# A change to a kernel

A Trainium2 kernel in raw Bass for eight cores. Each change is traced through the code before it is run; then its result is given, and at the end why.

## The inputs

From the reference program:

~~~python
kernel_name = 'mk_adaln_d1_jaxref_r4_36fe0e'
_drawn_inputs = setup_inputs
def setup_inputs(seed: int=0):
    np.random.seed(seed)
    _w = jnp.asarray
    def _L0_attn_setup():
        import jax, jax.numpy as jnp
        import numpy as np
        B, S, H_DIM = (2, 512, 512)
        N_HEADS, D_HEAD = (16, 128)
        key = jax.random.key(seed)
        k1, k2, k3 = jax.random.split(key, 3)
        x = jax.random.normal(k1, (B, S, H_DIM), dtype=jnp.float32)
        w_qkv = jax.random.normal(k2, (H_DIM, 3 * N_HEADS * D_HEAD), dtype=jnp.float32) * 0.02
        w_o = jax.random.normal(k3, (N_HEADS * D_HEAD, H_DIM), dtype=jnp.float32) * 0.02
        return {'x': x, 'w_qkv': w_qkv, 'w_o': w_o}
    _L0_attn_in = _L0_attn_setup()
    def _L0_ffn_setup():
        import jax, jax.numpy as jnp
        import numpy as np
        DIM = 512
        HID = 1408
        ZERO_POINT = 128.0
        def _qlinear(x, wq, scale):
            W = (wq.astype(jnp.float32) - ZERO_POINT) * scale[:, None]
            return jnp.einsum('bsd,hd->bsh', x, W)
        key = jax.random.key(seed)
        ks = jax.random.split(key, 7)
        B, S = (4, 512)
        sg = jax.random.uniform(ks[1], (HID,)) * (0.02 / np.sqrt(DIM)) + 0.0001
        su = jax.random.uniform(ks[3], (HID,)) * (0.02 / np.sqrt(DIM)) + 0.0001
        sd = jax.random.uniform(ks[5], (DIM,)) * (0.02 / np.sqrt(HID)) + 0.0001
        return {'x': jax.random.normal(ks[0], (B, S, DIM), dtype=jnp.float32), 'wq_gate': jax.random.randint(ks[2], (HID, DIM), 0, 64, dtype=jnp.int32), 's_gate': sg, 'wq_up': jax.random.randint(ks[4], (HID, DIM), 0, 64, dtype=jnp.int32), 's_up': su, 'wq_down': jax.random.randint(ks[6], (DIM, HID), 0, 64, dtype=jnp.int32), 's_down': sd}
    _L0_ffn_in = _L0_ffn_setup()
    _L0_c = _w((lambda *s: np.random.randn(*s).astype(np.float32) * 0.05)(8, 512))
    _L0_wmod = _w((lambda *s: np.random.randn(*s).astype(np.float32) * 0.05)(512, 6 * 512) * 512 ** (-0.5))
    _d = {'L0_attn_x': _L0_attn_in['x'], 'L0_attn_w_qkv': _L0_attn_in['w_qkv'], 'L0_attn_w_o': _L0_attn_in['w_o'], 'L0_ffn_wq_gate': _L0_ffn_in['wq_gate'], 'L0_ffn_s_gate': _L0_ffn_in['s_gate'], 'L0_ffn_wq_up': _L0_ffn_in['wq_up'], 'L0_ffn_s_up': _L0_ffn_in['s_up'], 'L0_ffn_wq_down': _L0_ffn_in['wq_down'], 'L0_ffn_s_down': _L0_ffn_in['s_down'], 'L0_c': _L0_c, 'L0_wmod': _L0_wmod}
    _x0 = _d['L0_attn_x']
    _d['L0_attn_x'] = jax.random.normal(jax.random.fold_in(jax.random.key(seed), 1), (8, 512, 512), dtype=_x0.dtype)
    del _x0
    return _d
def setup_inputs(seed=0):
    import zlib
    import numpy as np
    out = dict(_drawn_inputs(seed))
    spreads = {}
    factors = {'L0_ffn_s_gate': 8.0, 'L0_ffn_s_up': 8.0, 'L0_ffn_s_down': 8.0}
    for name, (base, spread) in spreads.items():
        noise = np.random.default_rng([zlib.crc32(name.encode()), seed]).standard_normal(out[name].shape)
        drawn = base * np.exp(spread * noise) if base else spread * noise
        out[name] = jnp.asarray(drawn.astype(out[name].dtype))
    for name, factor in factors.items():
        out[name] = (out[name] * factor).astype(out[name].dtype)
    return out
~~~

## The kernel

This version passes the check below. Parts that the changes do not touch are left out, as marked.

~~~python
import concourse.bass as bass
from concourse import mybir
from contextlib import ExitStack
B, S, D = 8, 512, 512
HEADS, DH = 16, 128
HID = 1408
P = 128
KT = D // P
ST = S // P
HT = HID // P
HALF = S // 2
GROUP = 4
SLOTS = 2 * GROUP
LAST = HEADS - 1
RAW = 4
SPARE = 2
WO_RAW = 3
ZERO_POINT = 128.0
EPS = 1e-5
NARROW = 2.0 ** 24
SCALE = float(DH) ** -0.5
RSQRT_SEED = float(0x5F1FFFF9)
RSQRT_A, RSQRT_B = 0.703952253, 2.38924456
HALLEY = 0.375 * RSQRT_A
WARM_UP = 44
SPREAD = 96
HI, LO = 0, 1
SHIFT, SCALE1 = 0, 1
DVE_COLS = (1, 2, 3)
ROW_GA, ROW_SB, ROW_CB, ROW_GB = range(4)
GATE_A, GATE_B = 0, 1
BANK_K, BANK_QV, BANK_E, BANK_SUM = 4, 5, 6, 7
BANK_WIDE = 4
BANK_PART = 4
AHEAD = 4
PIECES = [(t, slice(0, D)) for t in range(ST - 1)] + [(ST - 1, slice(0, D // 2)), (ST - 1, slice(D // 2, D))]
POOL_ADDS, DVE_ADDS = (0, 3), (1, 2, 4)
SP_STORES, ACT_STORES = (0, 2, 4), (1, 3)
WO_IN_UNIT = {2: [0, 1], 3: [2, 3], **{u: [u] for u in range(4, LAST - 1)}, LAST - 1: [LAST - 1, LAST]}
PART_UNIT = {ROW_GA: -1, ROW_SB: 5, ROW_CB: 7, ROW_GB: 9}
PART_OF = {u: r for r, u in PART_UNIT.items()}
PROJECTED = LAST - 1 - GROUP
FOLD_FROM = 1
F = P // 2
FIRST_CHECK = 4
FIRST_LOAD = 2
CHECKED = [HT - 1 - c for c in range(HT)]
def adaln_block(nc, x, wqkv, wo, wffn, scale_gate, scale_up, scale_down, c, wmod_cols, wmod_rows, out):
    f32, f32r, i32 = mybir.dt.float32, mybir.dt.float32r, mybir.dt.int32
    ALU, ACT, AX = mybir.AluOpType, mybir.ActivationFunctionType, mybir.AxisListType
    ctx = ExitStack()
    with ctx:
        def sb(name, shape, dt):
            return ctx.enter_context(nc.sbuf_tensor(name, shape, dt))
        def sem(name):
            return ctx.enter_context(nc.semaphore(name))
        def as_f32(ap):
            return ap.bitcast(f32)
# ... lines 59 to 80 left out
        ones = sb("ones", [P, 1], f32)
# ... lines 82 to 84 left out
        cS = sb("cS", [P, KT], f32)
# ... lines 86 to 107 left out
        part, gate_sign = silu[:, 0, :], silu[:, 1, :]
        cols_part = {k: gate_sign[:, n * P:(n + 1) * P] for n, k in enumerate(DVE_COLS)}
        raw = w_int[:, :].rearrange("p (r n) -> p r n", r=RAW)
        spare = wqkv_raw[:, :, :, :, :].rearrange("p b a k n -> p b (a k n)").bitcast(i32)
        staged = as_f32(w_int[:, :])
        cols_in = staged[:, 0:2 * KT * D].rearrange("p (k j a m) -> p k j a m", k=KT, j=KT, a=2)
        row_in = [staged[:, 2 * KT * D:3 * KT * D].rearrange("p (j n) -> p j n", j=KT), hF, hF, hF]
        ps = [ctx.enter_context(nc.psum_tensor(f"bank{i}", [P, 512], f32)) for i in range(8)]
        upper = prob[0:F, 0, :]
        d_c, d_scale = sem("d_c"), sem("d_scale")
        d_x = [sem(f"d_x{t}") for t in range(ST)]
        d_cols = [sem(f"d_cols{k}") for k in range(KT)]
        d_row = [sem(f"d_row{r}") for r in range(4)]
        d_wqk = [sem(f"d_wqk{i}") for i in range(2)]
        d_wv = [sem(f"d_wv{i}") for i in range(2)]
        d_w0 = [sem(f"d_w0_{a}") for a in "qkv"]
        d_wo = [sem(f"d_wo{i}") for i in range(WO_RAW)]
        d_int = [sem(f"d_int{i}") for i in range(RAW)]
        d_spare = [sem(f"d_spare{i}") for i in range(SPARE)]
        d_out = [sem(f"d_out{n}") for n in range(len(PIECES))]
        s_const, s_ones, s_cs = sem("s_const"), sem("s_ones"), sem("s_cs")
        s_colpart, s_cols, s_mod1 = sem("s_colpart"), sem("s_cols"), sem("s_mod1")
        s_part, s_parthi, s_partlo, s_row, s_guard, s_rowdone = (sem("s_part"), sem("s_parthi"), sem("s_partlo"),
                                                                 sem("s_row"), sem("s_guard"), sem("s_rowdone"))
        s_chain, s_xn, s_shift, s_xn_act = sem("s_chain"), sem("s_xn"), sem("s_shift"), sem("s_xn_act")
        s_xT, s_hF, s_hhi = sem("s_xT"), sem("s_hF"), sem("s_hhi")
        s_hlo_dve, s_hlo_pool = sem("s_hlo_dve"), sem("s_hlo_pool")
        s_wqkhi, s_wqklo, s_wvhi, s_wvlo = sem("s_wqkhi"), sem("s_wqklo"), sem("s_wvhi"), sem("s_wvlo")
        s_w0hi = sem("s_w0hi")
        s_wogate, s_wohi, s_wolo = sem("s_wogate"), sem("s_wohi"), sem("s_wolo")
        s_q, s_k, s_v = sem("s_q"), sem("s_k"), sem("s_v")
        s_qhi, s_qlo, s_khi, s_klo = sem("s_qhi"), sem("s_qlo"), sem("s_khi"), sem("s_klo")
        s_score, s_max, s_prob, s_inv = sem("s_score"), sem("s_max"), sem("s_prob"), sem("s_inv")
        s_psum, s_sumhi, s_sumlo, s_sum = sem("s_psum"), sem("s_sumhi"), sem("s_sumlo"), sem("s_sum")
        s_upper, s_fold = sem("s_upper"), sem("s_fold")
        s_vraw, s_vsum, s_vhi, s_vlo = sem("s_vraw"), sem("s_vsum"), sem("s_vhi"), sem("s_vlo")
        s_e, s_acc, s_before = sem("s_e"), sem("s_acc"), sem("s_before")
        s_square, s_wide, s_widemm, s_wide_count = sem("s_square"), sem("s_wide"), sem("s_widemm"), sem("s_wide_count")
        s_guhi, s_gulo, s_dhi, s_dlo = sem("s_guhi"), sem("s_gulo"), sem("s_dhi"), sem("s_dlo")
        s_gate, s_up, s_silu, s_hid, s_hidhi, s_hidlo = (sem("s_gate"), sem("s_up"), sem("s_silu"), sem("s_hid"),
                                                         sem("s_hidhi"), sem("s_hidlo"))
        s_down, s_total, s_gated = sem("s_down"), sem("s_total"), sem("s_gated")
        s_fin_dve, s_fin_pool = sem("s_fin_dve"), sem("s_fin_pool")
# ... lines 151 to 153 left out
        DVE_LO = [(0, 1, 2, 3), (0, 3), (0, 2, 3)]
        POOL_LO = [[k for k in range(KT) if k not in ks] for ks in DVE_LO]
        def item(which, k):
            return KT * which + k
        def int_loads(tile):
            return sum(1 for t in CHECKED if t % RAW == tile % RAW)
        def ffn_raw(t):
            slot = t if t < RAW + SPARE else t - RAW - SPARE
            return raw[:, slot, :] if slot < RAW else spare[:, slot - RAW, :]
        def wait_ffn_raw(engine, t):
            if t < RAW:
                engine.wait_ge(d_int[t], 16 * int_loads(t))
            elif t < RAW + SPARE:
                engine.wait_ge(d_spare[t - RAW], 16)
            elif t < 2 * RAW + SPARE:
                engine.wait_ge(d_int[t - RAW - SPARE], 16 * (int_loads(t - RAW - SPARE) + 1))
            else:
                engine.wait_ge(d_spare[t - 2 * RAW - SPARE], 32)
        def store(engine, n):
            t, cols = PIECES[n]
            if n in POOL_ADDS:
                engine.wait_ge(s_fin_pool, POOL_ADDS.index(n) + 1)
            else:
                engine.wait_ge(s_fin_dve, DVE_ADDS.index(n) + 1)
            engine.dma_start(out_v[t, :, cols], res[:, t, cols]).then_inc(d_out[n], 16)
        def e_done(group):
            return ST * (group + 1)
        def ffn_weights(t, part_, p):
            if t % AHEAD < 2:
                return w_hl[:, t % AHEAD, p, part_ * D:(part_ + 1) * D]
            if t % AHEAD == 2:
                return (q_hl, k_hl, sum_hl)[part_][:, p, :]
            return wo_hl[:, part_, p, :]
        def probs(u, j):
            return prob[:, j, :] if u == LAST and j < 2 else ps[j][:, :]
        def folds(u):
            return FOLD_FROM <= u < LAST
        def bank_cols(k):
            return 6 + k % 2
        def bank_v(h):
            return BANK_QV if h else BANK_E
        def gate_bank(t):
            return 2 * (t - 2) if t in (2, 3) else 4 + t % 2
        def up_bank(t):
            return 2 * (t - 2) + 1 if t in (2, 3) else 6 + t % 2
        def banks_before(t):
            return t - 4 if t < 6 else t - 2
        def transposed(half, k):
            if half == 0:
                return ps[k // 2][:, k % 2 * HALF:(k % 2 + 1) * HALF]
            return ps[4 + k][:, HALF:S]
        @block.sync
        def _(sp):
            def load_w0(a):
                sp.dma_start(wqkv_raw[:, 0, a, :, :], wqkv[0, :, a, :, :]).then_inc(d_w0[a], 16)
            def load_wqk(h):
                if h >= 2:
                    sp.wait_ge(s_wqklo, 2 * (h - 1))
                sp.dma_start(wqkv_raw[:, h % 2, 0:2, :, :], wqkv[h, :, 0:2, :, :]).then_inc(d_wqk[h % 2], 16)
            def load_wv(h):
                if h >= 2:
                    sp.wait_ge(s_wvlo, h - 1)
                sp.dma_start(wqkv_raw[:, h % 2, 2, :, :], wqkv[h, :, 2, :, :]).then_inc(d_wv[h % 2], 16)
            def load_wo(h):
                sp.dma_start(wo_raw[:, h % WO_RAW, :], wo[h * DH:(h + 1) * DH, :]).then_inc(d_wo[h % WO_RAW], 16)
            def load_int(tile):
                sp.dma_start(raw[:, tile % RAW, :], wffn[tile, :, :]).then_inc(d_int[tile % RAW], 16)
            def load_row(r):
                sp.dma_start(row_in[r][:, :, :], wmod_rows[r, :, :, :]).then_inc(d_row[r], 16)
            for t in range(ST):
                sp.dma_start(res[:, t, :], x_v[t, :, :]).then_inc(d_x[t], 16)
            for k in range(KT):
                sp.dma_start(cols_in[:, k, :, :, :], wmod_cols[k, :, :, :, :]).then_inc(d_cols[k], 16)
                if k == 2:
                    load_w0(0)
# ... lines 229 to 242 left out
            for u in range(HEADS):
# ... lines 244 to 255 left out
                if n == 0:
                    sp.wait_ge(s_cols, KT)
                    sp.wait_ge(s_part, KT)
                if RAW <= n < HT:
# ... lines 260 to 281 left out
        def _(pool):
            pool.memset(ones[:, :], 1.0).then_inc(s_const, 1)
            pool.memset(neg_zero[:, :], -ZERO_POINT).then_inc(s_const, 1)
            pool.memset(shift_scale0[:, SHIFT:SHIFT + 1], 0.0).then_inc(s_const, 1)
            pool.memset(shift_scale0[:, SCALE1:SCALE1 + 1], 1.0).then_inc(s_const, 1)
            pool.memset(ident[:, :], 0.0).then_inc(s_const, 1)
            pool.wait_ge(s_const, 5)
            pool.affine_select(out=ident[:, :], in_=ident[:, :], compare_op=ALU.not_equal, fill=1.0, base=0,
                               pattern=[[-1, P]], channel_multiplier=1).then_inc(s_const, 1)
            def split_part(h, a):
                cols = slice(a * D, (a + 1) * D)
                return pool.tensor_tensor(w_hl[:, h % 2, LO, cols],
                                          wqkv_raw[:, h % 2, a, :, :].rearrange("p k n -> p (k n)"),
                                          as_f32(w_hl[:, h % 2, HI, cols]), ALU.subtract)
            def split_wqk(h, parts=(0, 1)):
                for a in parts:
                    pool.wait_ge(s_wqkhi, 2 * h - 1)
                    split_part(h, a).then_inc(s_wqklo, 1)
            def split_wv(h):
                pool.wait_ge(s_wvhi, h + 1)
                split_part(h, 2).then_inc(s_wvlo, 1)
            def gate_wo(h):
                pool.wait_ge(s_rowdone, 1)
                pool.wait_ge(d_wo[h % WO_RAW], 16 * (h // WO_RAW + 1))
                pool.tensor_tensor(wo_raw[:, h % WO_RAW, :], wo_raw[:, h % WO_RAW, :], gates[:, GATE_A, :], ALU.mult).then_inc(s_wogate, 1)
            def split_wo(h):
                pool.wait_ge(s_wohi, h + 1)
                pool.tensor_tensor(wo_hl[:, h % SLOTS, LO, :], wo_raw[:, h % WO_RAW, :], as_f32(wo_hl[:, h % SLOTS, HI, :]),
                                   ALU.subtract).then_inc(s_wolo, 1)
            def v_lo(u):
                pool.wait_ge(s_vhi, u + 1)
                pool.tensor_tensor(v_hl[:, u % SLOTS, LO, :], v_sum[:, :], as_f32(v_hl[:, u % SLOTS, HI, :]),
                                   ALU.subtract).then_inc(s_vlo, 1)
            def split_h(which, cols):
                for k in POOL_LO[which]:
                    pool.wait_ge(s_hhi, item(which, k) + 1)
                    pool.tensor_tensor(hT_hl[:, LO, k, cols], hF[:, k, cols], as_f32(hT_hl[:, HI, k, cols]),
                                       ALU.subtract).then_inc(s_hlo_pool, 1)
            for a in range(2):
                pool.wait_ge(d_w0[a], 16)
                pool.tensor_copy(w_hl[:, 0, HI, a * D:(a + 1) * D],
                                 wqkv_raw[:, 0, a, :, :].rearrange("p k n -> p (k n)")).then_inc(s_w0hi, 1)
                pool.wait_ge(s_w0hi, a + 1)
                split_part(0, a).then_inc(s_wqklo, 1)
            split_wv(0)
            split_wqk(1)
            for u in range(LAST):
                if u + 2 < HEADS:
                    split_wqk(u + 2)
                if u:
                    v_lo(u - 1)
                heads = WO_IN_UNIT.get(u, [])
                for h in heads:
                    gate_wo(h)
                if u + 1 < HEADS:
                    split_wv(u + 1)
                if not folds(u):
                    pool.wait_ge(s_sumhi, u + 1)
                    pool.tensor_tensor(sum_hl[:, LO, :], prob_sum[:, :], as_f32(sum_hl[:, HI, :]), ALU.subtract).then_inc(s_sumlo, 1)
                for h in heads:
                    split_wo(h)
# ... lines 343 to 345 left out
            for n in POOL_ADDS:
                t, cols = PIECES[n]
                pool.wait_ge(s_gated, n + 1)
                pool.tensor_tensor(res[:, t, cols], res[:, t, cols], down[:, t, cols], ALU.add).then_inc(s_fin_pool, 1)
        @block.scalar
        def _(act):
            act.dma_start(cT[:, :], c).then_inc(d_c, 16)
            act.preload_act_table(ACT.Silu)
            act.wait_ge(d_c, 16)
            act.activation(cS[:, :], cT[:, :], ACT.Silu).then_inc(s_cs, 1)
            act.preload_act_table(ACT.Exp)
            act.wait_ge(s_const, 6)
            act.activation(ones_r[:, :], ident[:, :], ACT.Copy, scale=0.0, bias=1.0).then_inc(s_ones, 1)
            def wv_hi0():
                act.wait_ge(d_w0[2], 16)
                act.activation(w_hl[:, 0, HI, 2 * D:3 * D], wqkv_raw[:, 0, 2, :, :].rearrange("p k n -> p (k n)"),
                               ACT.Copy).then_inc(s_wvhi, 1)
            def wqk_hi(h):
                act.wait_ge(d_wqk[h % 2], 16 * ((h + 1) // 2))
                if h >= 2:
                    act.wait_ge(s_k, h - 1)
                act.activation(w_hl[:, h % 2, HI, 0:2 * D],
                               wqkv_raw[:, h % 2, 0:2, :, :].rearrange("p a k n -> p (a k n)"), ACT.Copy).then_inc(s_wqkhi, 2)
            def wv_hi(h):
                act.wait_ge(d_wv[h % 2], 16 * ((h + 1) // 2))
                if h >= 2:
                    act.wait_ge(s_v, h - 1)
                act.activation(w_hl[:, h % 2, HI, 2 * D:3 * D],
                               wqkv_raw[:, h % 2, 2, :, :].rearrange("p k n -> p (k n)"), ACT.Copy).then_inc(s_wvhi, 1)
            def wo_hi(h):
                act.wait_ge(s_wogate, h + 1)
                if h >= SLOTS:
                    act.wait_ge(s_e, e_done(h // GROUP - 2))
                act.activation(wo_hl[:, h % SLOTS, HI, :], wo_raw[:, h % WO_RAW, :], ACT.Copy).then_inc(s_wohi, 1)
            def q_hi(h):
                act.wait_ge(s_q, h + 1)
                act.activation(q_hl[:, HI, :], ps[BANK_QV][:, :], ACT.Copy, scale=SCALE).then_inc(s_qhi, 1)
            def k_hi(h):
                act.wait_ge(s_k, h + 1)
                act.activation(k_hl[:, HI, :], ps[BANK_K][:, :], ACT.Copy).then_inc(s_khi, 1)
            def exps(u):
                if u:
                    act.wait_ge(s_psum, u)
                if u == LAST:
                    act.wait_ge(s_fold, LAST - FOLD_FROM)
                for j in range(ST):
                    act.wait_ge(s_max, ST * u + j + 1)
                    act.activation(probs(u, j), ps[j][:, :], ACT.Exp, bias=neg_max[:, j:j + 1],
                                   accum_out=row_sum[:, j:j + 1]).then_inc(s_prob, 1)
            def upper_half(u):
                act.wait_ge(s_psum, u + 1)
                if u > FOLD_FROM:
                    act.wait_ge(s_fold, u - FOLD_FROM)
                act.activation(upper, ps[ST - 1][F:P, :], ACT.Copy).then_inc(s_upper, 1)
            def sum_hi(u):
                if u:
                    act.wait_ge(s_sum, u)
                if folds(u):
                    act.wait_ge(s_fold, u - FOLD_FROM + 1)
                    act.activation(sum_hl[0:F, HI, :], ps[ST - 1][0:F, :], ACT.Copy).then_inc(s_sumhi, 1)
                else:
                    act.wait_ge(s_psum, u + 1)
                    act.activation(sum_hl[:, HI, :], prob_sum[:, :], ACT.Copy).then_inc(s_sumhi, 1)
            def v_copy(u):
                act.wait_ge(s_v, u + 1)
                if u:
                    act.wait_ge(s_vsum, u)
                act.activation(v_raw[:, :], ps[bank_v(u)][:, :], ACT.Copy).then_inc(s_vraw, 1)
            def v_hi(u):
                act.wait_ge(s_vsum, u + 1)
                if u >= SLOTS:
                    act.wait_ge(s_e, e_done(u // GROUP - 2))
                act.activation(v_hl[:, u % SLOTS, HI, :], v_sum[:, :], ACT.Copy).then_inc(s_vhi, 1)
            def part_hi(n):
                act.wait_ge(s_part, KT * ((ROW_GA, ROW_GB)[n] + 1))
                act.activation(part_hl[:, HI, :], part, ACT.Copy).then_inc(s_parthi, 1)
            def square(n):
                tile = CHECKED[n]
                loads = sum(1 for t in CHECKED[:n + 1] if t % RAW == tile % RAW)
                act.wait_ge(d_int[tile % RAW], 16 * loads)
                keep = tile < RAW
                if keep:
                    act.wait_ge(s_part, 4 * KT)
                act.activation(squared if keep else as_f32(raw[:, tile % RAW, :]), raw[:, tile % RAW, :], ACT.Square,
                               bias=neg_zero[:, :], accum_out=squares[:, n:n + 1]).then_inc(s_square, 1)
            def modulate(k, cols, in_, shift, scale):
                act.activation(hF[:, k, cols], in_, ACT.Identity, scale=scale, bias=shift).then_inc(s_hF, 1)
            def modulate_half(half):
                cols = slice(half * HALF, (half + 1) * HALF)
                for k in range(KT):
                    act.wait_ge(s_xT, KT + 2 * half + k // 2 + 1)
                    modulate(k, cols, transposed(half, k), mod2[:, SHIFT, k:k + 1], mod2[:, SCALE1, k:k + 1])
            def gate_up_weights(t):
# ... lines 439 to 454 left out
            def down_weights(t):
                if t >= AHEAD:
                    act.wait_ge(s_down, t - AHEAD + 1)
                elif t == 2:
                    act.wait_ge(s_sum, HEADS)
                act.activation(ffn_weights(t, 2, HI), ffn_raw(t)[:, 2 * D:3 * D], ACT.Copy,
                               bias=-ZERO_POINT).then_inc(s_dhi, 1)
# ... lines 462 to 464 left out
            for k in range(KT):
                act.wait_ge(s_xT, k + 1)
                act.wait_ge(s_mod1, k + 1)
                act.activation(ps[k][:, :], ps[k][:, :], ACT.Identity, scale=mod1[:, k, SCALE1:SCALE1 + 1],
                               bias=mod1[:, k, SHIFT:SHIFT + 1]).then_inc(s_hF, 1)
# ... lines 470 to 530 left out
        def _(dve):
            chain = [0]
            def steps_done():
                dve.wait_ge(s_chain, chain[0])
            def count(ins):
                ins.then_inc(s_chain, 1)
                chain[0] += 1
            def link(ins):
                count(ins)
                steps_done()
            def ln_stats(t):
                count(dve.bn_stats(bn[:, t, :], res[:, t, :]))
# ... lines 543 to 558 left out
            def normalise(t):
                dve.tensor_scalar(xn[:, t, :], res[:, t, :], mv[:, t, 0:1], rstd[:, t:t + 1],
                                  ALU.subtract, ALU.mult).then_inc(s_xn, 1)
            def h_hi(which, cols, k):
                dve.wait_ge(s_hF, item(which, k) + 1)
                dve.tensor_copy(hT_hl[:, HI, k, cols], hF[:, k, cols]).then_inc(s_hhi, 1)
            def h_lo(which, cols, k):
                dve.wait_ge(s_hhi, item(which, k) + 1)
                dve.tensor_tensor(hT_hl[:, LO, k, cols], hF[:, k, cols], as_f32(hT_hl[:, HI, k, cols]),
                                  ALU.subtract).then_inc(s_hlo_dve, 1)
            def split_h(which, cols):
                for pair in ((0, 1), (2, 3)):
                    for k in pair:
                        h_hi(which, cols, k)
                    for k in pair:
                        if k in DVE_LO[which]:
                            h_lo(which, cols, k)
            def maxima(u):
                for j in range(ST):
                    dve.wait_ge(s_score, ST * u + j + 1)
                    dve.tensor_reduce(neg_max[:, j:j + 1], ps[j][:, :], AX.X, ALU.max, negate=True).then_inc(s_max, 1)
            def sum_probs(u, between=None):
                dve.wait_ge(s_prob, ST * u + ST)
# ... lines 582 to 596 left out
            def sum_last():
# ... lines 598 to 600 left out
                dve.wait_ge(s_inv, ST * LAST + 1)
                dve.tensor_scalar(ps[2][:, :], ps[2][:, :], inv_sum[:, 2:3], None, ALU.mult).then_inc(s_inv, 1)
                dve.wait_ge(s_inv, ST * LAST + 2)
                dve.scalar_tensor_tensor(prob_sum[:, :], prob[:, 0, :], inv_sum[:, 0:1], ps[2][:, :],
                                         ALU.mult, ALU.add).then_inc(s_inv, 1)
                dve.wait_ge(s_inv, ST * LAST + 3)
                dve.scalar_tensor_tensor(ps[3][:, :], ps[3][:, :], inv_sum[:, 3:4], prob_sum[:, :],
                                         ALU.mult, ALU.add).then_inc(s_inv, 1)
                dve.wait_ge(s_inv, ST * LAST + 4)
                dve.scalar_tensor_tensor(prob_sum[:, :], prob[:, 1, :], inv_sum[:, 1:2], ps[3][:, :],
                                         ALU.mult, ALU.add).then_inc(s_psum, 1)
            def fold(u):
                dve.wait_ge(s_upper, u - FOLD_FROM + 1)
                dve.tensor_tensor(ps[ST - 1][0:F, :], ps[ST - 1][0:F, :], upper, ALU.add).then_inc(s_fold, 1)
            def sum_lo(u):
                dve.wait_ge(s_sumhi, u + 1)
                dve.tensor_tensor(sum_hl[F:P, HI, :], ps[ST - 1][0:F, :], as_f32(sum_hl[0:F, HI, :]),
                                  ALU.subtract).then_inc(s_sumlo, 1)
            def q_lo(h):
                dve.wait_ge(s_qhi, h + 1)
                dve.scalar_tensor_tensor(q_hl[:, LO, :], ps[BANK_QV][:, :], SCALE, as_f32(q_hl[:, HI, :]),
                                         ALU.mult, ALU.subtract).then_inc(s_qlo, 1)
            def k_lo(h):
                dve.wait_ge(s_khi, h + 1)
                dve.tensor_tensor(k_hl[:, LO, :], ps[BANK_K][:, :], as_f32(k_hl[:, HI, :]), ALU.subtract).then_inc(s_klo, 1)
            def scale_v(u):
                dve.wait_ge(s_vraw, u + 1)
                dve.wait_ge(s_sum, u + 1)
                if u:
                    dve.wait_ge(s_vlo, u)
                dve.tensor_tensor(v_sum[:, :], v_raw[:, :], ps[BANK_SUM][:, :], ALU.mult).then_inc(s_vsum, 1)
            def accumulate(n, t, bank):
                dve.wait_ge(s_e, n + 1)
                dve.tensor_tensor(res[:, t, :], ps[bank][:, :], res[:, t, :], ALU.add).then_inc(s_acc, 1)
            def row_part(r, blocks=range(KT)):
                dve.wait_ge(d_row[r], 16)
                if r:
                    dve.wait_ge(s_row, r)
                total = part if r else ps[BANK_SUM][:, :]
                if 0 in blocks:
                    dve.tensor_scalar(total, row_in[r][:, 0, :], cS[:, 0:1], None, ALU.mult).then_inc(s_part, 1)
                for j in blocks:
                    if j == 0:
                        continue
                    dve.wait_ge(s_part, KT * r + j)
                    dve.scalar_tensor_tensor(total if j < KT - 1 else part, row_in[r][:, j, :], cS[:, j:j + 1], total,
                                             ALU.mult, ALU.add).then_inc(s_part, 1)
            def part_lo(n):
                dve.wait_ge(s_parthi, n + 1)
                dve.tensor_tensor(part_hl[:, LO, :], part, as_f32(part_hl[:, HI, :]), ALU.subtract).then_inc(s_partlo, 1)
            def row_finish(r):
                dve.wait_ge(s_row, r + 1)
                if r in (ROW_SB, ROW_CB):
                    kind = SHIFT if r == ROW_SB else SCALE1
                    dve.tensor_scalar(mod2[:, kind, :], ps[BANK_SUM][:, 0:KT], float(kind == SCALE1), None, ALU.add).then_inc(s_rowdone, 1)
                    return
                n = (ROW_GA, ROW_GB).index(r)
# ... lines 658 to 660 left out
                dve.wait_ge(s_guard, steps + 1)
                dve.scalar_tensor_tensor(gate, ps[BANK_SUM][:, :], 4.0, gate_sign, ALU.mult, ALU.mult).then_inc(s_guard, 1)
                dve.wait_ge(s_guard, steps + 2)
                if r == ROW_GB:
                    gate_end(n).then_inc(s_guard, 1)
                    dve.wait_ge(s_guard, steps + 3)
                    dve.wait_ge(d_scale, 48)
                    dve.tensor_tensor(gate, gate, sd_row[:, :], ALU.mult).then_inc(s_rowdone, 1)
            def gate_end(n):
                gate = gates[:, n, :]
                return dve.scalar_tensor_tensor(gate, gate, 0.5, gate_sign, ALU.max, ALU.mult)
            def gate_a_end():
                dve.wait_ge(s_guard, 2)
                gate_end(GATE_A).then_inc(s_rowdone, 1)
                dve.sem_inc(s_guard, 2)
            def col_part(k, between=None):
                n = DVE_COLS.index(k)
                dve.wait_ge(d_cols[k], 16)
                dve.wait_ge(s_cs, 1)
                total = ps[BANK_PART][:, n * P:(n + 1) * P]
                cols = lambda j: cols_in[:, k, j, SCALE1, :]
                dve.tensor_scalar(total, cols(0), cS[:, 0:1], None, ALU.mult).then_inc(s_colpart, 1)
                if between:
                    between()
                for j in range(1, KT):
                    dve.wait_ge(s_colpart, KT * n + j)
                    dve.scalar_tensor_tensor(total if j < KT - 1 else cols_part[k], cols(j), cS[:, j:j + 1], total,
                                             ALU.mult, ALU.add).then_inc(s_colpart, 1)
            def mod1_cols(k):
                dve.wait_ge(s_cols, k + 1)
                dve.tensor_tensor(mod1[:, k, :], ps[bank_cols(k)][:, 0:2 * SPREAD:SPREAD], shift_scale0[:, :],
                                  ALU.add).then_inc(s_mod1, 1)
            def h_lo_first(k):
                dve.wait_ge(s_hhi, k + 1)
                dve.tensor_tensor(hT_hl[:, LO, k, :], ps[k][:, :], as_f32(hT_hl[:, HI, k, :]), ALU.subtract).then_inc(s_hlo_dve, 1)
            dve.wait_ge(s_const, 4)
            for t in range(ST):
                dve.wait_ge(d_x[t], 16)
                ln_stats(t)
            ln_rstd(range(ST))
            normalise(0)
            dve.scalar_tensor_tensor(xn_shift[:, :], mv[:, ST - 1, 0:1], -1.0, rstd[:, ST - 1:ST], ALU.mult, ALU.mult).then_inc(s_shift, 1)
            for t in range(1, ST - 1):
                normalise(t)
            mod1_cols(0)
            col_part(1)
            col_part(2, lambda: mod1_cols(1))
            h_lo_first(0)
            mod1_cols(2)
            col_part(3)
            h_lo_first(1)
            mod1_cols(3)
            for k in range(2, KT):
                h_lo_first(k)
            row_part(ROW_GA, range(KT - 1))
            q_lo(0)
            k_lo(0)
            row_part(ROW_GA, [KT - 1])
            for u in range(HEADS):
                starts, ends = PART_OF.get(u), PART_OF.get(u - 1)
                if 0 <= u - 1 - GROUP < PROJECTED:
                    accumulate(u - 1 - GROUP, (u - 1) % ST, BANK_E)
                maxima(u)
                if u:
                    scale_v(u - 1)
                if ends in (ROW_GA, ROW_GB):
                    part_lo((ROW_GA, ROW_GB).index(ends))
                if u < LAST:
                    sum_probs(u, [None, lambda: q_lo(u + 1)])
                    k_lo(u + 1)
                else:
                    sum_last()
                if folds(u):
                    fold(u)
# ... lines 735 to 759 left out
            def accumulate_last(t):
                accumulate(PROJECTED + t, t, t)
                dve.wait_ge(s_acc, PROJECTED + t + 1)
                ln_stats(t)
# ... lines 764 to 777 left out
            def gate_up_lo(t):
                dve.wait_ge(s_guhi, 2 * (t + 1))
                for a in range(2):
                    lo_part(t, a).then_inc(s_gulo, 1)
            def down_lo(t):
                dve.wait_ge(s_dhi, t + 1)
                lo_part(t, 2).then_inc(s_dlo, 1)
            def lo_part(t, a):
                return dve.scalar_tensor_tensor(ffn_weights(t, a, LO), ffn_raw(t)[:, a * D:(a + 1) * D], -ZERO_POINT,
                                                as_f32(ffn_weights(t, a, HI)), ALU.add, ALU.subtract)
            def ffn(narrow):
# ... lines 789 to 795 left out
                for t in range(HT):
                    dve.wait_ge(s_silu, t + 1)
                    dve.wait_ge(s_up, t + 1)
                    dve.scalar_tensor_tensor(hidF[:, t % 2, :], ps[up_bank(t)][:, :], su_col[:, t:t + 1], silu[:, t % 2, :],
                                             ALU.mult, ALU.mult).then_inc(s_hid, 1)
                    dve.wait_ge(s_hid, t + 1)
                    if t >= 4:
# ... lines 803 to 817 left out
            def gated(n, t, cols):
                dve.wait_ge(s_total, t + 1)
                into = down[:, t, cols] if n in POOL_ADDS else ps[t][:, cols]
                dve.tensor_tensor(into, ps[t][:, cols], gates[:, GATE_B, cols], ALU.mult).then_inc(s_gated, 1)
            def add(n, t, cols):
                dve.wait_ge(s_gated, n + 1)
                dve.tensor_tensor(res[:, t, cols], ps[t][:, cols], res[:, t, cols], ALU.add).then_inc(s_fin_dve, 1)
            gated(0, *PIECES[0])
            for n in (1, 2):
# ... lines 827 to 832 left out
        def _(pe):
            ALL_PASSES = ((LO, HI), (HI, LO), (HI, HI))
            def product(out_, lhsT_hl, rhs_hl, start, stop, passes=ALL_PASSES):
                for n, (left, right) in enumerate(passes):
                    ins = pe.matmul(out_, lhsT_hl(left), rhs_hl(right), start=start and n == 0,
                                    stop=stop and n == len(passes) - 1)
                return ins
            def wait_h(which, k):
                for ks, s_hlo in ((DVE_LO, s_hlo_dve), (POOL_LO, s_hlo_pool)):
                    if k in ks[which]:
                        pe.wait_ge(s_hlo, sum(len(before) for before in ks[:which]) + ks[which].index(k) + 1)
            def products_of_h(out_, weights, which, cols, steps, start, stop):
                for n, (k, (left, right)) in enumerate(steps):
                    if right == HI:
                        pe.wait_ge(s_hhi, item(which, k) + 1)
                    else:
                        wait_h(which, k)
                    ins = pe.matmul(out_, weights(left, k), hT_hl[:, right, k, cols], start=start and n == 0,
                                    stop=stop and n == len(steps) - 1)
                return ins
            def project_first_q(his, los, start, stop):
                steps = [(k, (w, HI)) for k in his for w in (HI, LO)] + [(k, (HI, LO)) for k in los]
                return products_of_h(ps[BANK_QV][:, :], lambda p, k: w_hl[:, 0, p, k * DH:(k + 1) * DH], 0, slice(0, S),
                                     steps, start, stop)
            def project(a, h, bank, blocks=range(KT)):
                for k in blocks:
                    o = a * D + k * DH
                    last = product(ps[bank][:, :], lambda p: w_hl[:, h % 2, p, o:o + DH],
                                   lambda p: hT_hl[:, p, k, :], k == 0, k == KT - 1)
                if blocks[-1] == KT - 1:
                    last.then_inc((s_q, s_k, s_v)[a], 1)
            def project_q(h, blocks=range(KT)):
                pe.wait_ge(s_wqklo, 2 * h + 1)
                if h <= 2:
                    pe.wait_ge(s_qlo, h)
                else:
                    pe.wait_ge(s_vraw, h - 1)
                project(0, h, BANK_QV, blocks)
            def project_k(h, blocks=range(KT)):
                pe.wait_ge(s_wqklo, 2 * h + 2)
                project(1, h, BANK_K, blocks)
            def project_v(h, blocks=range(KT)):
                pe.wait_ge(s_wvlo, h + 1)
                if 0 < h < LAST:
                    pe.wait_ge(s_qlo, h + 2)
                elif h == LAST:
                    pe.wait_ge(s_vraw, h)
                project(2, h, bank_v(h), blocks)
            def scores(u):
                pe.wait_ge(s_qlo, u + 1)
                pe.wait_ge(s_klo, u + 1)
                if u:
                    pe.wait_ge(s_psum, u)
                for j in range(ST):
                    if folds(u - 1) and j == ST - 1:
                        pe.wait_ge(s_sumlo, u)
                    product(ps[j][:, :], lambda p: q_hl[:, p, j * P:(j + 1) * P], lambda p: k_hl[:, p, :],
                            True, True).then_inc(s_score, 1)
            def query_sums(u):
                pe.wait_ge(s_sumlo, u + 1)
# ... lines 893 to 905 left out
            def project_out(bank, t, heads, start, stop):
                for h in heads:
                    ins = product(ps[bank][:, :], lambda p: v_hl[:, h % SLOTS, p, t * P:(t + 1) * P],
                                  lambda p: wo_hl[:, h % SLOTS, p, :], start and h == heads[0], stop and h == heads[-1])
                return ins
            def project_group(u):
                group, t = u // GROUP - 1, u % ST
                heads = range(GROUP * group, GROUP * (group + 1))
                pe.wait_ge(s_vlo, heads[-1] + 1)
                pe.wait_ge(s_wolo, heads[-1] + 1)
                if u > GROUP:
                    pe.wait_ge(s_acc, u - GROUP)
                project_out(BANK_E, t, heads, True, True).then_inc(s_e, 1)
            def modulation_row(u, r):
                if u:
                    pe.wait_ge(s_vsum, u)
                if r in (ROW_GA, ROW_GB):
                    pe.wait_ge(s_partlo, (ROW_GA, ROW_GB).index(r) + 1)
                    for p in (LO, HI):
                        ins = pe.matmul(ps[BANK_SUM][:, :], ones_r[:, :], part_hl[:, p, :], start=p == LO, stop=p == HI)
                else:
                    pe.wait_ge(s_part, KT * (r + 1))
                    for k in range(KT):
                        ins = pe.matmul(ps[BANK_SUM][:, k:k + 1], part[:, k * P:(k + 1) * P], ones[:, :], start=True, stop=True)
                ins.then_inc(s_row, 1)
            def warm(count):
                for i in range(count):
                    pe.transpose(ps[7][:, i % 4 * P:(i % 4 + 1) * P], ident[:, :], ident[:, :])
            def modulation_col(k, a):
                column = ps[bank_cols(k)][:, a * SPREAD:(a + 1) * SPREAD]
                if k >= 2 and a == SHIFT:
                    pe.wait_ge(s_mod1, k - 1)
                if k in DVE_COLS and a == SCALE1:
                    pe.wait_ge(s_colpart, KT * (DVE_COLS.index(k) + 1))
                    ins = pe.matmul(column, cols_part[k], ones[:, :].broadcast_to([P, SPREAD]), start=True, stop=True)
                else:
                    pe.wait_ge(d_cols[k], 16)
                    for j in range(KT):
                        ins = pe.matmul(column, cols_in[:, k, j, a, :], cS[:, j:j + 1].broadcast_to([P, SPREAD]),
                                        start=j == 0, stop=j == KT - 1)
                if a == SCALE1:
                    ins.then_inc(s_cols, 1)
            def transpose_tile(t):
                half, o = t // 2, t % 2 * P
                pe.wait_ge(s_xn, ST + t)
                for k in range(KT):
                    ins = pe.transpose(transposed(half, k)[:, o:o + P], xn[:, t, k * P:(k + 1) * P], ident[:, :])
                    if t % 2 and k % 2:
                        ins.then_inc(s_xT, 1)
            def gate_up(t, cols, passes, which=None, done=True, between=None):
                for half, (bank, sem_done, sem_read) in enumerate(((gate_bank(t), s_gate, s_silu), (up_bank(t), s_up, s_hid))):
                    if t >= AHEAD:
                        pe.wait_ge(sem_read, banks_before(t) + 1)
                    weights = lambda p, k: ffn_weights(t, half, p)[:, k * P:(k + 1) * P]
# ... lines 960 to 970 left out
            def project_down(t, tiles, passes):
                for j in tiles:
                    ins = product(ps[j][:, :], lambda p: hid_hl[:, t % 4, p, j * P:(j + 1) * P],
                                  lambda p: ffn_weights(t, 2, p), t == 0, t == HT - 1, passes)
                return ins
# ... lines 976 to 979 left out
                def wait_down(t):
                    pe.wait_ge(s_hidlo, t + 1)
                    pe.wait_ge(d_ready, t + 1)
                def transpose_second():
                    for t in (2, 3):
                        transpose_tile(t)
# ... lines 986 to 1010 left out
                for j in range(ST):
                    if j > 1:
                        project_down(a, (j,), down_passes)
                    if j:
                        project_down(b, (j,), down_passes)
                    project_down(last, (j,), down_passes).then_inc(s_total, 1)
            pe.wait_ge(s_const, 6)
            with pe.Fori(0, WARM_UP // 4):
                warm(4)
            pe.wait_ge(s_cs, 1)
            modulation_col(0, SHIFT)
            modulation_col(0, SCALE1)
            for t in range(ST):
                if t < ST - 1:
                    pe.wait_ge(s_xn, t + 1)
                else:
                    pe.wait_ge(s_xn_act, 1)
                for k in range(KT):
                    ins = pe.transpose(ps[k][:, t * P:(t + 1) * P], xn[:, t, k * P:(k + 1) * P], ident[:, :])
                    if t == ST - 1:
                        ins.then_inc(s_xT, 1)
            modulation_col(1, SHIFT)
            modulation_col(1, SCALE1)
            modulation_col(2, SHIFT)
            modulation_col(2, SCALE1)
            modulation_col(3, SHIFT)
            pe.wait_ge(s_wqklo, 1)
            project_first_q([0], [0], True, False)
            project_first_q([1], [], False, False)
            modulation_col(3, SCALE1)
            first_k = (lambda p: w_hl[:, 0, p, D:D + DH]), (lambda p: hT_hl[:, p, 0, :])
            pe.wait_ge(s_w0hi, 2)
            product(ps[BANK_K][:, :], *first_k, True, False, ((HI, LO), (HI, HI)))
            project_first_q([], [1], False, False)
            pe.wait_ge(s_wqklo, 2)
            product(ps[BANK_K][:, :], *first_k, False, False, ((LO, HI),))
            project_k(0, [1])
            project_first_q([2], [2], False, False)
            project_k(0, [2])
            project_first_q([3], [3], False, True).then_inc(s_q, 1)
            project_k(0, [3])
            pe.wait_ge(s_ones, 1)
            project_v(0, range(KT - 1))
            for u in range(LAST):
                scores(u)
                if u:
                    query_sums(u - 1)
                project_q(u + 1, range(1, KT) if u == 1 else range(KT))
                project_k(u + 1)
                if u == 0:
                    project_v(0, [KT - 1])
                    project_q(2, [0])
# ... lines 1063 to 1085 left out
            pe.wait_ge(s_wide, 2)
            pe.matmul(ps[BANK_WIDE][0:1, 0:1], wide[:, :], ones[:, :], start=True, stop=True).then_inc(s_widemm, 1)
            pe.wait_ge(s_vlo, HEADS)
            pe.wait_ge(s_wolo, HEADS)
            for t in (0, 1):
                project_out(t, t, [LAST], False, True).then_inc(s_e, 1)
            project_out(2, 2, [*early, LAST - 1, LAST], False, True).then_inc(s_e, 1)
            project_out(3, 3, before, True, False).then_inc(s_before, 1)
            for t in (0, 1):
                transpose_tile(t)
            project_out(3, 3, [*early, LAST - 1, LAST], False, True).then_inc(s_e, 1)
            pe.wait_ge(s_wide_count, 1)
            wide_weights = pe.value_load(wide_count[0:1, 0:1], min_val=0, max_val=P)
# ... lines 1099 to 1102 left out
def kernel(**inputs):
# ... lines 1104 to 1126 left out
    t = {name: nc.dram_tensor(name, v.shape, _mybir.dt.from_np(v.dtype), kind="ExternalInput").ap() for name, v in maps[0].items()}
    out = nc.dram_tensor("out", (S, D), _mybir.dt.float32, kind="ExternalOutput").ap()
# ... lines 1129 to 1133 left out
~~~

## The check

Each version is built for the chip and then run in the instruction-level simulator with its race detector on. The run must end, and the outputs must be finite and agree with the reference within bounds. A version can fail by a data race, a semaphore race, a deadlock, NaN or inf, wrong values, a read of memory that it has not written, or a refusal by the build. The simulator fills memory that was never written with NaN and refuses most reads of bytes that still belong to an earlier tile. The race detector takes semaphore waits and drains, with what follows from them, as order. Queue order serves between TensorE's matmuls and transposes, except in the row-tile case below; on another engine it does not order a compute instruction's write after an earlier compute instruction's read, whatever the distance. It also counts as data races, when nothing orders them, two engines on one PSUM bank and 32-partition quadrant, reads included; two matmuls from different row tiles of one tiling mode into one bank and quadrant; and two Pool instructions in which different Q7 cores both read or both write the same 16 partitions, the cores being counted from each operand's start partition. A wait on an engine's compute instruction covers its earlier compute instructions. Most reads of SBUF or PSUM bytes last written under another tensor's name are refused, padding included.

## Change 1, to the kernel above

~~~diff
--- before.py
+++ after.py
@@ -22,11 +22,12 @@
 RSQRT_SEED = float(0x5F1FFFF9)
 RSQRT_A, RSQRT_B = 0.703952253, 2.38924456
 HALLEY = 0.375 * RSQRT_A
-WARM_UP = 44
+WARM_UP = 48
 SPREAD = 96
 HI, LO = 0, 1
 SHIFT, SCALE1 = 0, 1
 DVE_COLS = (1, 2, 3)
+POOL_COL = 1
 ROW_GA, ROW_SB, ROW_CB, ROW_GB = range(4)
 GATE_A, GATE_B = 0, 1
 BANK_K, BANK_QV, BANK_E, BANK_SUM = 4, 5, 6, 7
@@ -126,7 +127,7 @@
         d_spare = [sem(f"d_spare{i}") for i in range(SPARE)]
         d_out = [sem(f"d_out{n}") for n in range(len(PIECES))]
         s_const, s_ones, s_cs = sem("s_const"), sem("s_ones"), sem("s_cs")
-        s_colpart, s_cols, s_mod1 = sem("s_colpart"), sem("s_cols"), sem("s_mod1")
+        s_colpart, s_colpool, s_cols, s_mod1 = sem("s_colpart"), sem("s_colpool"), sem("s_cols"), sem("s_mod1")
         s_part, s_parthi, s_partlo, s_row, s_guard, s_rowdone = (sem("s_part"), sem("s_parthi"), sem("s_partlo"),
                                                                  sem("s_row"), sem("s_guard"), sem("s_rowdone"))
         s_chain, s_xn, s_shift, s_xn_act = sem("s_chain"), sem("s_xn"), sem("s_shift"), sem("s_xn_act")
@@ -317,6 +318,13 @@
                     pool.wait_ge(s_hhi, item(which, k) + 1)
                     pool.tensor_tensor(hT_hl[:, LO, k, cols], hF[:, k, cols], as_f32(hT_hl[:, HI, k, cols]),
                                        ALU.subtract).then_inc(s_hlo_pool, 1)
+            pool.wait_ge(d_cols[POOL_COL], 16)
+            pool.wait_ge(s_xn, 1)
+            pool.tensor_tensor(part.rearrange("p (j m) -> p j m", j=KT), cols_in[:, POOL_COL, :, SHIFT, :],
+                               cS[:, :].unsqueeze(2).broadcast_to([P, KT, P]), ALU.mult).then_inc(s_colpool, 1)
+            for n, half in enumerate((2 * P, P)):
+                pool.wait_ge(s_colpool, n + 1)
+                pool.tensor_tensor(part[:, 0:half], part[:, 0:half], part[:, half:2 * half], ALU.add).then_inc(s_colpool, 1)
             for a in range(2):
                 pool.wait_ge(d_w0[a], 16)
                 pool.tensor_copy(w_hl[:, 0, HI, a * D:(a + 1) * D],
@@ -705,12 +713,10 @@
             mod1_cols(0)
             col_part(1)
             col_part(2, lambda: mod1_cols(1))
+            col_part(3, lambda: mod1_cols(2))
             h_lo_first(0)
-            mod1_cols(2)
-            col_part(3)
-            h_lo_first(1)
             mod1_cols(3)
-            for k in range(2, KT):
+            for k in range(1, KT):
                 h_lo_first(k)
             row_part(ROW_GA, range(KT - 1))
             q_lo(0)
@@ -935,7 +941,10 @@
                 column = ps[bank_cols(k)][:, a * SPREAD:(a + 1) * SPREAD]
                 if k >= 2 and a == SHIFT:
                     pe.wait_ge(s_mod1, k - 1)
-                if k in DVE_COLS and a == SCALE1:
+                if (k, a) == (POOL_COL, SHIFT):
+                    pe.wait_ge(s_colpool, 3)
+                    ins = pe.matmul(column, part[:, 0:P], ones[:, :].broadcast_to([P, SPREAD]), start=True, stop=True)
+                elif k in DVE_COLS and a == SCALE1:
                     pe.wait_ge(s_colpart, KT * (DVE_COLS.index(k) + 1))
                     ins = pe.matmul(column, cols_part[k], ones[:, :].broadcast_to([P, SPREAD]), start=True, stop=True)
                 else:
@@ -1029,15 +1038,16 @@
                     ins = pe.transpose(ps[k][:, t * P:(t + 1) * P], xn[:, t, k * P:(k + 1) * P], ident[:, :])
                     if t == ST - 1:
                         ins.then_inc(s_xT, 1)
+            modulation_col(2, SHIFT)
             modulation_col(1, SHIFT)
             modulation_col(1, SCALE1)
-            modulation_col(2, SHIFT)
             modulation_col(2, SCALE1)
             modulation_col(3, SHIFT)
             pe.wait_ge(s_wqklo, 1)
-            project_first_q([0], [0], True, False)
+            project_first_q([0], [], True, False)
             project_first_q([1], [], False, False)
             modulation_col(3, SCALE1)
+            project_first_q([], [0], False, False)
             first_k = (lambda p: w_hl[:, 0, p, D:D + DH]), (lambda p: hT_hl[:, p, 0, :])
             pe.wait_ge(s_w0hi, 2)
             product(ps[BANK_K][:, :], *first_k, True, False, ((HI, LO), (HI, HI)))
~~~

### Trace

1. The diff, hunk by hunk:
- `WARM_UP` 44 to 48: the PE loop `pe.Fori(0, WARM_UP // 4)`, bank 7. `POOL_COL = 1` is new.
- One new semaphore, `s_colpool`.
- Pool, before its `d_w0` loop: waits on `d_cols[1]` and `s_xn`, then a broadcast multiply and two folding adds into `part`, reading `cols_in[:, 1, :, SHIFT, :]` and `cS`.
- DVE: `mod1_cols(2)` moves inside `col_part(3)`; `h_lo_first(0)` comes after it and `h_lo_first(1)` after `mod1_cols(3)`.
- PE `modulation_col`: (1, SHIFT) multiplies `part[:, 0:P]` with `ones` after `s_colpool >= 3`.
- PE order: (2, SHIFT) moves ahead of (1, SHIFT); the `los` step for k = 0 moves after (3, SCALE1).

2. Warm-up: 48 // 4 = 12 trips, each four transposes of `ident` into bank 7 at columns 0, 128, 256 and 384. The first later writer of bank 7 is also PE, in queue order. Nothing depends on the count.

3. Shapes of the Pool work. `cols_in` views 2·4·512 = 4096 columns as k = 4, j = 4, a = 2, so m = 128. `cols_in[:, 1, :, 0, :]` is [128, 4, 128]. `cS` is [P, KT], unsqueezed and broadcast to [128, 4, 128]. `part` is `silu[:, 0, :]`, 512 columns, viewed as [128, 4, 128]. All operands are in SBUF, and GpSimd has no PSUM operand here. The shapes agree.

4. Arithmetic of the fold. With `half` = 256, columns 0:256 gain 256:512; with `half` = 128, columns 0:128 gain 128:256. Before trip n Pool waits `s_colpool >= n + 1`, that is 1 and then 2. The total is 3, matching `pe.wait_ge(s_colpool, 3)`. The matmul with `ones` sums over partitions, giving the sum over j and p of `cols·cS`, the value the four-step PE group gave. Every operand starts at partition 0, so each Q7 core stays on its own partitions, and the waits order the dependent trips.

5. Each input of the first Pool multiply needs a writer ordered before it. `cols_in[:, 1]` is written by SP's DMA with `.then_inc(d_cols[k], 16)`, and `pool.wait_ge(d_cols[POOL_COL], 16)` covers the full count. `cS` is written by ScalarE: `act.activation(cS[:, :], cT[:, :], ACT.Silu).then_inc(s_cs, 1)`. Does Pool wait on `s_cs`? Its earlier wait in the printed block is `s_const >= 5`, its own semaphore. The new waits are `d_cols[1]` and `s_xn >= 1`. None names `s_cs`.

6. Does either wait imply `s_cs` transitively? The printed SP stream issues the four `x` loads and then `cols_in` for k = 0 and 1 with no wait in between, so `d_cols[1]` carries nothing from ScalarE.

`s_xn` reaches 1 at `normalise(0)` on DVE. Ahead of it on DVE are `dve.wait_ge(s_const, 4)` (Pool memsets), `dve.wait_ge(d_x[t], 16)`, `ln_stats`, and `ln_rstd(range(ST))`, whose body is left out. The printed DVE wait on `s_cs` is in `col_part`, issued after the three `normalise` calls and `mod1_cols(0)`. PE's `pe.wait_ge(s_cs, 1)` reaches DVE first through `s_cols`, in `mod1_cols(0)`, also later. So the printed lines give no path from the `cS` write to the Pool read.

7. Could the omitted `ln_rstd` hold such a path? The printed helpers around it, `count`, `link` and `steps_done`, use `s_chain`, incremented by DVE instructions. In the printed code ScalarE's handover for the first normalisation goes the other way, through `s_shift`, after `normalise(0)`. Nothing printed makes the row statistics depend on `cS`. This remains the one unseen place.

8. Does timing excuse it? `cS` needs a small DMA and an activation, while `s_xn` follows four larger loads and the statistics, so the right value is probably there. The detector counts waits and what follows from them, not elapsed time. The Trainium skill's overview says engines run in parallel, each with its own instruction stream, and synchronise only through semaphores. The accesses are a ScalarE write and a Pool read of the same 128×4 floats.

9. Reuse of `part`. DVE next writes it in `row_part(ROW_GA, [KT - 1])`. Before that, `mod1_cols(1)` waits `s_cols >= 2`, incremented by PE's (1, SCALE1) matmul, queued after the (1, SHIFT) matmul that reads `part`. That covers the PE read and, through `s_colpool`, the Pool writes. The staging area is refilled only after `sp.wait_ge(s_cols, KT)`, which covers Pool's read of `cols_in` likewise.

10. Banks 6 and 7 under the new order.
- (2, SHIFT) writes bank 6 after `s_mod1 >= 1`, so `mod1_cols(0)` has read it.
- (1, SHIFT) and (1, SCALE1) write bank 7, taking `s_cols` to 2; `mod1_cols(1)` reads bank 7, and PE's next write is in bank 6.
- (2, SCALE1) waits `s_colpart >= 8` and takes `s_cols` to 3.
- (3, SHIFT) waits `s_mod1 >= 2` before bank 7; `mod1_cols(2)` reads bank 6 meanwhile.
- Bank 6 is next written by `project_v(0)`, after (3, SCALE1) waited `s_colpart >= 12`, whose DVE instructions follow `mod1_cols(2)`.

No collision appears.

11. Is there a cycle? `col_part(2)` pauses for `s_cols` 2, which needs `s_colpart` 4 and `s_colpool` 3, both available. `col_part(3)` pauses for `s_cols` 3, which needs `s_colpart` 8, already done. PE's (3, SCALE1) needs 12, reached before `h_lo_first(0)`. The moved `project_first_q([], [0], ...)` needs `s_hlo_dve` 1, and `mod1_cols(3)` needs `s_cols` 4, incremented ahead of that step. `first_k` reads the LO half of block 0 after the moved step's wait. The ScalarE lines producing `s_hhi` are partly left out, but block 0 preceded `mod1_cols(3)` before as well. No new cycle is visible.

12. Weighing. Semaphore counts, folds, bank order and PE accumulation hold: bank 5 opens with `start` on block 0 and its other step only adds. The fault met first is the Pool multiply reading `cS` with nothing printed ordering it after ScalarE's Silu. It is independent of schedule for a detector based on waits. The forecast is a data race on `cS`, with the unseen `ln_rstd` body as the remaining doubt.

Verdict before the run: it fails with a data race (chance of passing: 17 in 100).

### Result

The version failed with a data race.

~~~text
RaceCondition: Single-core race (core 0)
READ(cS) without proper synchronization with prior op WRITE(cS) which is Activation instruction #2, but this READ is only synchronized with Activation instructions through #0.
Prior Instruction I-464 : ACT Activation wait:S[d_c]>=16 out=[dt.float32@cS_set:[[4, 128], [1, 4]]] in=[dt.float32@cT_set:[[4, 128], [1, 4]], 0, 1, 0] func=ActivationFunctionType.Silu  update:S[s_cs]++1
Current Instruction I-232 :  PL TensorTensor wait:S[s_xn]>=1 out=[dt.float32@silu_set:[[1024, 128], [1, 512]]] in=[dt.float32@w_int_set+1024:[[6144, 128], [256, 4], [1, 128]], dt.float32@cS_set:[[4, 128], [1, 4], [0, 128]]] op=AluOpType.mult  update:S[s_colpool]++1
~~~

## Trying a fix

Steps 5 and 6 of the trace found this fault. The message's READ(cS) is I-232, Pool's multiply held by `s_xn` >= 1; the WRITE(cS) is I-464, ScalarE's Silu, which increments `s_cs`. Pool knows Activation only through #0, the write is #2. The repair is a Pool wait on `s_cs`.

~~~diff
--- before.py
+++ after.py
@@ -320,4 +320,5 @@
                                        ALU.subtract).then_inc(s_hlo_pool, 1)
             pool.wait_ge(d_cols[POOL_COL], 16)
+            pool.wait_ge(s_cs, 1)
             pool.wait_ge(s_xn, 1)
             pool.tensor_tensor(part.rearrange("p (j m) -> p j m", j=KT), cols_in[:, POOL_COL, :, SHIFT, :],
~~~

The Silu is the instruction that raises `s_cs` to 1, so the new wait orders the `cS` write before Pool's read. It adds no cycle: the Silu needs only `d_c`. The count of `s_cs` is unchanged. Remaining risks are faults the first one hid: the reuse of `part`, whose readers and writers the trace found ordered, and the new order of banks 5 to 7 among left-out ScalarE lines. These weigh lightly. Chance of passing: 84 in 100.

The patched version passed the check.

The pass confirms that the wait on `s_cs` removes the race and that the check finds no further fault; the patched version was not run on a chip. The patch cures the fault with one wait, attached to the Silu's own increment, and keeps every part of the change. No other printed Pool line reads `cS`, and the check found no race in the left-out ones. The new PE order and the fold passed only together with the rest; no run tested them alone.

## Why change 1 failed

The deciding rule is that between these engines only semaphore waits and drains, with what follows from them, give order. It comes from the check's description. Before the change Pool did not read `cS` in the printed lines: column 1's shift was multiplied on PE, behind `pe.wait_ge(s_cs, 1)`.

On a chip the order is equally missing: a late Silu would give column 1's shift from stale `cS`. The row statistics probably take longer than the Silu, so a wrong value would be rare (not run).

The trace in hindsight. Steps 5 and 6 decided it, and they hold. Step 7 left a doubt over `ln_rstd`, whose body is left out; the message settles it, since nothing in that body carries the Silu to Pool. Steps 9 to 11 found no second fault in the reuse of `part`, the banks or the waiting order; the patched version keeps those lines, and its pass agrees in the simulator. Step 11 relied in part on ScalarE lines left out for `s_hhi`, which it said.

To carry over. When work is added on another engine, list each operand of the new instruction with its writer, and check that waits or drains order the instruction after that writer, directly or through other engines; a wait on a later-looking event of a third engine does not count unless that event is itself ordered after the writer.
